# A change to a kernel

A Trainium2 kernel in Tile for eight cores. Each change is traced through the code before it is run; then its result is given, and at the end why.

## The inputs

From the reference program:

~~~python
kernel_name = 'mk_macaron_d1_jaxref_r4_4f53df'
~~~

The reference program's inputs, by name, type and shape, before any split over the cores:

~~~text
L0_attn_x: bfloat16 [8, 2048, 256]
L0_attn_Uq: bfloat16 [8, 32, 32]
L0_attn_Vq: bfloat16 [8, 32, 32]
L0_attn_bq: bfloat16 [8, 32]
L0_attn_Uk: bfloat16 [8, 32, 32]
L0_attn_Vk: bfloat16 [8, 32, 32]
L0_attn_bk: bfloat16 [8, 32]
L0_attn_Uv: bfloat16 [8, 32, 32]
L0_attn_Vv: bfloat16 [8, 32, 32]
L0_attn_bv: bfloat16 [8, 32]
L0_ffn_w_router: bfloat16 [256]
L0_ffn_W_qkv: bfloat16 [768, 256]
L0_ffn_W_out: bfloat16 [256, 256]
L0_ffn_g1: bfloat16 [256]
L0_ffn_g2: bfloat16 [256]
L0_ffn_W1: bfloat16 [682, 256]
L0_ffn_W2: bfloat16 [682, 256]
L0_ffn_W3: bfloat16 [256, 682]
~~~

## The kernel

This version passes the check below. Parts that the changes do not touch are left out, as marked.

~~~python
import numpy as np
import concourse.bass as bass
import concourse.tile as tile
from concourse import mybir
BF = mybir.dt.bfloat16
F16 = mybir.dt.float16
F32 = mybir.dt.float32
I32 = mybir.dt.int32
ACT = mybir.ActivationFunctionType
ALU = mybir.AluOpType
AX = mybir.AxisListType
P = 128
T = 2048
D = 256
NT = 16
NX = 270
ALLC = ("core_a", "core_b", "hbm")
def input_shard_spec():
    return {"L0_attn_x": (ALLC, None, None)}
def kernel(tc, ins, outs):
    Kern(tc, ins, outs).run()
class Kern:
    def __init__(self, tc, ins, outs):
        self.tc, self.nc = tc, tc.nc
        self.ins = {k[3:]: v for k, v in ins.items()}
        self.out = outs[0]
    SHARED = {"f_P16": "g0", "rv15": "g0", "f_Pb": "g1", "rvf": "g1", "ub": "g4", "f_u": "g4", "wqkv": "g5", "AmT": "g5", "tk_j1": "g6", "f_q0p": "g6", "tk_j2": "g7", "f_q1p": "g7", "xn": "g2", "hn2": "g2", "xnT": "g3", "base": "g3", "raw": "rv"}
    def st(self, shape, dt, name, bufs=None):
        return self.sb.tile(shape, dt, name=name, tag=self.SHARED.get(name, name), bufs=bufs or 1)
    def pm(self, shape, dt=F32, name="pm"):
        return self.psm.tile(shape, dt, name=name, tag="m")
    def psc(self, shape, dt=F32):
        return self.pss.tile(shape, dt, name="sc", tag="sc")
    def copy(self, dst, src, act):
        if act:
            self.nc.scalar.activation(dst, src, ACT.Copy)
        else:
            self.nc.vector.tensor_copy(out=dst, in_=src)
    def rsqrt(self, y, v, shape, tag, steps=3):
        nc = self.nc
        t = self.st(shape, F32, "rs_t" + tag, bufs=2)
        ti = self.st(shape, I32, "rs_i" + tag, bufs=2)
        nc.vector.tensor_scalar(out=ti[:], in0=v.bitcast(I32), scalar1=1, scalar2=None, op0=ALU.logical_shift_right)
        nc.vector.tensor_scalar(out=y.bitcast(I32), in0=ti[:], scalar1=-1.0, scalar2=float(0x5F3759DF), op0=ALU.mult, op1=ALU.add)
        for _ in range(steps):
            nc.vector.scalar_tensor_tensor(out=t[:], in0=y, scalar=-0.5, in1=y, op0=ALU.mult, op1=ALU.mult)
            nc.vector.tensor_tensor(out=t[:], in0=t[:], in1=v, op=ALU.mult)
            nc.vector.scalar_tensor_tensor(out=y, in0=t[:], scalar=1.5, in1=y, op0=ALU.add, op1=ALU.mult)
    def split3(self, dst, src, shape, tag, n=3):
        nc = self.nc
        r = self.st(shape, F32, "sp" + tag, bufs=2)
        cur = src
        for i in range(n):
            nc.vector.tensor_copy(out=dst(i), in_=cur)
            if i < n - 1:
                nc.vector.tensor_tensor(out=r[:], in0=cur, in1=dst(i), op=ALU.subtract)
                cur = r[:]
    def run(self):
        tc, nc = self.tc, self.nc
        with (
            tc.tile_pool(name="sb", bufs=1) as self.sb,
            tc.psum_pool(name="psm", bufs=2) as self.psm,
            tc.psum_pool(name="pss", bufs=2) as self.pss,
            tc.psum_pool(name="psa", bufs=2) as self.psa,
        ):
            self.load()
            self.stats1()
            self.stream()
            self.ffn2()
    def load(self):
        tc, nc, st, ins = self.tc, self.nc, self.st, self.ins
        x = ins["attn_x"][0].rearrange("(p t) d -> p t d", p=P)
        self.xe = xe = st([P, NT, NX], BF, "xe")
        for i in range(4):
            (nc.sync if i % 2 == 0 else nc.scalar).dma_start(out=xe[:, 4 * i : 4 * i + 4, 0:D], in_=x[:, 4 * i : 4 * i + 4, :])
        i128 = np.eye(P, dtype=np.float32)
        tri = np.triu(np.ones((P, P), np.float32), 1)
# ... lines 78 to 83 left out
        W = tbl.shape[1]
        dr = nc.inline_tensor(np.ascontiguousarray(tbl), name="ctab")
        self.ct = ct = st([P, W], F32, "ct")
        nc.sync.dma_start(out=ct[:], in_=dr[:, :])
        self.idf = ct[:, 0:P]
        self.cp, self.cp1 = ct[:, 384:385], ct[:, 385:386]
# ... lines 90 to 93 left out
        uv = st([P, 6, 2, 32], BF, "uv")
        for i, n in enumerate(("Uq", "Vq", "Uk", "Vk", "Uv", "Vv")):
            (nc.sync, nc.scalar)[i % 2].dma_start(out=uv[:, i], in_=ins["attn_" + n][:, :, :].rearrange("(c j) o r -> (j o) c r", c=2))
        bqk_b = st([P, 4], BF, "bqk_b")
        nc.sync.dma_start(out=bqk_b[:, 0:2], in_=ins["attn_bq"][:, :].rearrange("(c j) o -> (j o) c", c=2))
        nc.scalar.dma_start(out=bqk_b[:, 2:4], in_=ins["attn_bk"][:, :].rearrange("(c j) o -> (j o) c", c=2))
        self.bvb = bvb = st([P, D], BF, "bvb")
        nc.sync.dma_start(out=bvb[:], in_=ins["attn_bv"][:, :].rearrange("h o -> (h o)").partition_broadcast(P))
        gb = st([P, 4], BF, "gb")
        nc.sync.dma_start(out=gb[:, 0:2], in_=ins["ffn_g1"][:].rearrange("(c p) -> p c", p=P))
        nc.scalar.dma_start(out=gb[:, 2:4], in_=ins["ffn_g2"][:].rearrange("(c p) -> p c", p=P))
        wqkv = st([P, 6, D], BF, "wqkv")
        nc.sync.dma_start(out=wqkv[:], in_=ins["ffn_W_qkv"][:, :].rearrange("(c p) d -> p c d", p=P))
        wout = st([P, 2, D], BF, "wout")
        nc.scalar.dma_start(out=wout[:], in_=ins["ffn_W_out"][:, :].rearrange("(c p) d -> p c d", p=P))
        raw = st([P, 4608], BF, "raw")
        w12 = raw[:, 0:3072].rearrange("p (i c d) -> p i c d", i=2, c=6)
        nc.gpsimd.memset(w12[:, :, 5, :], 0.0)
        for i, n in enumerate(("ffn_W1", "ffn_W2")):
            nc.sync.dma_start(out=w12[:, i, 0:5], in_=ins[n][0:640, :].rearrange("(c p) d -> p c d", p=P))
            nc.scalar.dma_start(out=w12[0:42, i, 5], in_=ins[n][640:682, :])
        w3 = raw[:, 3072:4608].rearrange("p (c d) -> p c d", c=2)
        nc.gpsimd.memset(w3[:, :, 682:768], 0.0)
        nc.sync.dma_start(out=w3[:, :, 0:682], in_=ins["ffn_W3"][:, :].rearrange("(c p) d -> p c d", p=P))
        self.idb = st([P, P], BF, "idb")
        nc.vector.tensor_copy(out=self.idb[:], in_=self.idf)
# ... lines 120 to 151 left out
        nc.vector.scalar_tensor_tensor(out=self.thr0[:], in0=self.cp, scalar=tw[:, 0:1], in1=self.lo0[:], op0=ALU.mult, op1=ALU.add)
        ub = st([P, 6, 2, 4, 32], BF, "ub")
        for i in range(6):
            nc.gpsimd.tensor_tensor(
                out=ub[:, i], in0=uv[:, i].unsqueeze(2).to_broadcast([P, 2, 4, 32]),
                in1=blk4.unsqueeze(1).unsqueeze(3).to_broadcast([P, 2, 4, 32]), op=ALU.mult)
        self.wat = st([P, 3, 2, P], F16, "wat")
        for i in range(3):
            pt = self.pm([P, 2, P], BF)
            for c in range(2):
                nc.tensor.transpose(pt[:, c], ub[:, 2 * i, c].rearrange("p j r -> p (j r)"), self.idb[:])
            ut = st([P, 2, P], BF, "ut", bufs=2)
            nc.vector.tensor_copy(out=ut[:], in_=pt[:])
            pw = self.pm([P, 2, P])
            for c in range(2):
                nc.tensor.matmul(pw[:, c], ub[:, 2 * i + 1, c].rearrange("p j r -> p (j r)"), ut[:, c], start=True, stop=True)
            nc.vector.tensor_copy(out=self.wat[:, i], in_=pw[:])
        self.wqk = st([P, 2, 2, 16, 32], BF, "wqk")
        nc.gpsimd.memset(self.wqk[:], 0.0)
        self.wv = st([P, 2, D], BF, "wv")
        self.wo = st([P, 2, D], BF, "wo")
# ... lines 173 to 175 left out
        def ev(dst, src, mul=None):
            nonlocal k
            k += 1
            if k % 2:
                nc.scalar.activation(dst, src, ACT.Copy, scale=mul or 1.0)
            elif mul:
                nc.vector.tensor_scalar(out=dst, in0=src, scalar1=mul, scalar2=None, op0=ALU.mult)
            else:
                nc.vector.tensor_copy(out=dst, in_=src)
        def tr(dst_src):
            pt = self.pm([P, 8, P], BF)
            for j, (_, s) in enumerate(dst_src):
                nc.tensor.transpose(pt[:, j], s, self.idb[:])
            return pt
        def ffn_weights():
            for i in range(2):
                yield
                pt = tr([(0, wqkv[:, 2 * i + oc, ic * P : ic * P + P]) for ic in range(2) for oc in range(2)])
                for ic in range(2):
                    ev(self.wqk[:, i, ic, :, 0:16], pt[:, 2 * ic : 2 * ic + 2].rearrange("p a (h e) -> p (a h) e", e=16))
# ... lines 196 to 211 left out
        nc, st = self.nc, self.st
# ... lines 213 to 236 left out
    def ln_score(self, q4, mv, dot, n, tag):
        nc, st = self.nc, self.st
        ve = st([P, n], F32, "lf_ve" + tag, bufs=2)
        m, r, s = (q4[:, i, :] for i in (0, 1, 3))
        nc.vector.tensor_scalar(out=ve[:], in0=mv[:, :, 1], scalar1=1e-5, scalar2=None, op0=ALU.add)
        u = st([P, n], F32, "lf_u" + tag, bufs=2)
        nc.vector.scalar_tensor_tensor(out=u[:], in0=mv[:, :, 0], scalar=self.rc[:, 1:2], in1=dot[:], op0=ALU.mult, op1=ALU.subtract)
        self.rsqrt(r, ve[:], [P, n], tag)
        nc.vector.scalar_tensor_tensor(out=s, in0=u[:], scalar=-1.0, in1=r, op0=ALU.mult, op1=ALU.mult)
        nc.vector.tensor_copy(out=m, in_=mv[:, :, 0])
    def ln_rms(self, q4, mv, n, tag):
        nc, st = self.nc, self.st
        r, rh = q4[:, 1, :], q4[:, 2, :]
        u = st([P, n], F32, "lf_u" + tag, bufs=2)
        w = st([P, n], F32, "lf_w" + tag, bufs=2)
        nc.vector.tensor_tensor(out=w[:], in0=r, in1=r, op=ALU.mult)
        nc.vector.tensor_tensor(out=w[:], in0=w[:], in1=mv[:, :, 1], op=ALU.mult)
        nc.vector.tensor_scalar(out=w[:], in0=w[:], scalar1=1e-6, scalar2=None, op0=ALU.add)
        self.rsqrt(u[:], w[:], [P, n], tag)
        nc.vector.tensor_tensor(out=rh, in0=u[:], in1=r, op=ALU.mult)
    def stats1(self):
        nc, st = self.nc, self.st
        mv = st([P, NT, 2], F32, "mv")
        dot = st([P, NT], F32, "dot")
        self.row_stats(lambda t: self.xe[:, t, 0:D], range(NT), list(range(1, NT, 2)), mv, dot, "A")
        self.q4 = q4 = st([P, 4, NT], F32, "q4")
        self.ln_score(q4, mv, dot, NT, "A")
# ... lines 264 to 271 left out
        nc.vector.tensor_tensor(out=c[:], in0=c[:], in1=a[:], op=ALU.mult)
        self.xn = xn = st([P, NT, D], F16, "xn")
        nmc = st([P, NT], F32, "nmc")
        nc.vector.scalar_tensor_tensor(out=nmc[:], in0=q4[:, 0, :], scalar=-1.0, in1=c[:], op0=ALU.mult, op1=ALU.mult)
        def norm(t):
            if t in (3, 4, 5, 6, 7):
                nc.scalar.activation(xn[:, t], self.xe[:, t, 0:D], ACT.Identity, scale=c[:, t : t + 1], bias=nmc[:, t : t + 1])
            else:
                e = nc.vector if t in (15, 0, 1, 2) else nc.gpsimd
                e.tensor_scalar(out=xn[:, t], in0=self.xe[:, t, 0:D], scalar1=q4[:, 0, t : t + 1], scalar2=c[:, t : t + 1], op0=ALU.subtract, op1=ALU.mult)
        self.norm = norm
        self.mv = mv
    def topk(self, s, background=None):
        nc, st = self.nc, self.st
        sa = [self.psc([P, 8, P]) for _ in range(2)]
        for t in range(NT):
            nc.tensor.matmul(sa[t // 8][:, t % 8], s[:, t : t + 1].to_broadcast([P, P]), self.idf, start=True, stop=True)
        if background:
            background()
        tw, td = self.tw, self.td
        lo, thr = self.lo0, self.thr0
        for it in range(4):
            j1 = st([P, 1024], BF, "tk_j1")
            j2 = st([P, 1024], BF, "tk_j2")
            c1 = st([P, 1], F32, "tk_c1", bufs=2)
            c2 = st([P, 1], F32, "tk_c2", bufs=2)
# ... lines 298 to 303 left out
            pn = self.pm([P, 1])
            nc.tensor.matmul(pn[:], self.onesb[:], ind[:], start=True, stop=True)
            l1 = st([P, 1], F32, "tk_l1", bufs=2)
            nc.vector.scalar_tensor_tensor(out=l1[:], in0=tw[:, it : it + 1], scalar=-1.0 if it < 3 else -4.0, in1=lo[:], op0=ALU.mult, op1=ALU.add)
# ... lines 308 to 317 left out
    def scan(self, m, n):
        nc, st = self.nc, self.st
        sc = st([P, NT], BF, "px_s", bufs=2)
        nc.vector.tensor_tensor_scan(out=sc[:, 0:n], data0=self.ones16[:, 0:n], data1=m[:, 0:n], initial=0.0, op0=ALU.mult, op1=ALU.add)
        return sc
    def onehot(self, slot, name, eng):
        sel = self.st([P, NT, P], BF, name)
        for t in range(NT):
            eng[t % len(eng)].tensor_scalar(out=sel[:, t], in0=self.rowb[:], scalar1=slot[:, t : t + 1], scalar2=None, op0=ALU.is_equal)
        return sel
    def select1(self):
        nc, st = self.nc, self.st
        m = self.topk(self.q4[:, 3, :], lambda: [self.norm(t) for t in [15] + list(range(15))])
        sc = self.scan(m, 15)
        pp = self.pm([P, 3])
        nc.tensor.matmul(pp[:, 0:1], self.trib[:], sc[:, 14:15], start=True, stop=True)
        nc.tensor.matmul(pp[:, 1:2], self.trib[:], m[:, 15:16], start=True, stop=True)
        nc.tensor.matmul(pp[:, 2:3], self.onesb[:], sc[:, 14:15], start=True, stop=True)
        pf = st([P, 3], F32, "s1_pf")
        nc.vector.tensor_copy(out=pf[:], in_=pp[:])
        slot = st([P, NT], F32, "slot")
        slb = st([P, NT], BF, "slb")
        nc.vector.tensor_scalar(out=slot[:, 0:15], in0=sc[:, 0:15], scalar1=pf[:, 0:1], scalar2=None, op0=ALU.add)
        nc.vector.tensor_scalar(out=slot[:, 15:16], in0=pf[:, 1:2], scalar1=pf[:, 2:3], scalar2=1.0, op0=ALU.add, op1=ALU.add)
        mf = st([P, NT], F32, "mf")
        nc.vector.scalar_tensor_tensor(out=mf[:], in0=slot[:], scalar=128.5, in1=m[:], op0=ALU.is_lt, op1=ALU.mult)
        nc.vector.tensor_tensor(out=slb[:], in0=slot[:], in1=mf[:], op=ALU.mult)
        um = st([P, NT], F32, "um")
        nc.vector.tensor_scalar(out=um[:], in0=mf[:], scalar1=-1.0, scalar2=1.0, op0=ALU.mult, op1=ALU.add)
        self.rk = rk = st([P, 1], F32, "rk15")
        nc.vector.tensor_tensor(out=rk[:], in0=self.cp1, in1=pf[:, 1:2], op=ALU.subtract)
        nc.vector.tensor_scalar(out=rk[:], in0=rk[:], scalar1=um[:, 15:16], scalar2=mf[:, 15:16], op0=ALU.mult, op1=ALU.subtract)
        self.slot = slot
        nc.vector.tensor_tensor(out=slot[:], in0=slot[:], in1=mf[:], op=ALU.mult)
        self.slb, self.um = slb, um
        self.Am = st([P, 15, P], BF, "Am")
        self.Dm = st([P, 15, P], BF, "Dm")
        self.xnT = st([P, 2, T], F16, "xnT")
        self.QT = st([P, 2, T], F16, "QT")
        self.KT = st([P, 2, T], F16, "KT")
        self.V = st([P, NT, 8, 33], F16, "V")
        nc.gpsimd.memset(self.V[:, :, :, 32:33], 1.0)
    def perm_block(self, b):
        nc = self.nc
        n = min(4, 15 - 4 * b)
        (nc.gpsimd if b else nc.vector).tensor_tensor(
            out=self.Dm[:, 4 * b : 4 * b + n], in0=self.idb[:].unsqueeze(1).to_broadcast([P, n, P]),
            in1=self.um[:, 4 * b : 4 * b + n].unsqueeze(2).to_broadcast([P, n, P]), op=ALU.mult)
        pb = self.pm([P, 4, P])
        for j in range(n):
            nc.tensor.matmul(pb[:, j], self.slb[:, 4 * b + j : 4 * b + j + 1].to_broadcast([P, P]), self.idb[:], start=True, stop=True)
        nc.vector.tensor_scalar(out=self.Am[:, 4 * b : 4 * b + n], in0=pb[:, 0:n], scalar1=self.rk[:], scalar2=None, op0=ALU.is_equal)
    def permute(self, b, c, act):
        nc = self.nc
        n = min(4, 15 - 4 * b)
        pt = self.pm([P, 4, P])
        cs = slice(c * P, c * P + P)
        nc.tensor.matmul(pt[:, 0:n], self.xn[:, 15, cs], self.Am[:, 4 * b : 4 * b + n], start=True, stop=False, skip_group_check=True)
        for j in range(n):
            nc.tensor.matmul(pt[:, j], self.xn[:, 4 * b + j, cs], self.Dm[:, 4 * b + j], start=False, stop=j == n - 1, skip_group_check=True)
        self.copy(self.xnT[:, c, 512 * b : 512 * b + n * P].rearrange("p (a e) -> p a e", e=P), pt[:, 0:n], act)
    def proj_qk(self, i, c, s0, s1, act):
        nc = self.nc
        dst = (self.QT, self.KT)[i]
        pq = self.pm([P, 512])
        nc.tensor.matmul(pq[:, 0 : s1 - s0], self.wat[:, i, c], self.xnT[:, c, s0:s1], start=True, stop=True)
        b = self.bqk[:, 2 * i + c : 2 * i + c + 1]
        if act:
            nc.scalar.activation(dst[:, c, s0:s1], pq[:, 0 : s1 - s0], ACT.Identity, bias=b)
        else:
            nc.vector.tensor_scalar(out=dst[:, c, s0:s1], in0=pq[:, 0 : s1 - s0], scalar1=b, scalar2=None, op0=ALU.add)
    def proj_v(self, c, t0, n, act):
        nc = self.nc
        pv = self.pm([P, 4, P])
        for j in range(n):
            t = t0 + j
            nc.tensor.matmul(pv[:, j], self.xnT[:, c, t * P : t * P + P], self.wat[:, 2, c], start=True, stop=True)
        self.copy(self.V[:, t0 : t0 + n, 4 * c : 4 * c + 4, 0:32], pv[:, 0:n].rearrange("p t (h e) -> p t h e", e=32), act)
    def stream(self):
        nc, st = self.nc, self.st
        self.mv2 = st([P, NT, 2], F32, "mv2")
        self.dot2 = st([P, NT], F32, "dot2")
        self.q42 = st([P, 4, NT], F32, "q42")
        self.xe2 = st([P, NT, NX], F16, "xe2")
        self.x2 = st([P, NT, D], F32, "x2")
        self.tid = st([P, NT], F32, "tid")
        self.part = {}
        self.acc = {}
        self.pend = []
        self.select1()
        first = [(0, 0), (0, 1), (1, 0), (1, 1), (0, 2), (0, 3), (1, 2), (1, 3)] + [(2, hp) for hp in range(4)]
        rest = [(3, hp) for hp in range(4)]
        lead = [(0, 0, kt) for kt in range(15)]
        units = [(qb, hp, kt) for qb, hp in first[1:] for kt in range(15)]
        late = [(qb, hp, 15) for qb, hp in sorted(first)] + [(qb, hp, kt) for qb, hp in rest for kt in range(NT)]
        for b in range(4):
            n = min(4, 15 - 4 * b)
            self.perm_block(b)
            self.permute(b, 0, False)
            self.proj_qk(1, 0, 512 * b, 512 * b + n * P, b == 0)
            if b == 0:
                self.proj_qk(0, 0, 0, 512, False)
            self.proj_v(0, 4 * b, n, False)
            for u in lead[4 * b : 4 * b + 4]:
                self.unit(u)
        side = self.side_early()
        n = 0
        for i, u in enumerate(units):
            self.unit(u)
            n -= 1
            if n <= 0:
                n = next(side, 1000)
        for _ in side:
            pass
        side = self.side_late()
        for u in late:
            self.unit(u)
            next(side, None)
        for _ in side:
            pass
        self.unit(None)
    def unit(self, u):
        nc, st = self.nc, self.st
        if u:
            qb, hp, kt = u
            ps = self.psc([P, 2, 512])
            for hh in range(2):
                h = 2 * hp + hh
                rg = slice(32 * (h % 4), 32 * (h % 4) + 32)
                nc.tensor.matmul(ps[:, hh], self.KT[rg, h // 4, kt * P : kt * P + P], self.QT[rg, h // 4, qb * 512 : qb * 512 + 512], start=True, stop=True)
            pt = st([P, 2, 512], BF, "pt", bufs=4)
            exp = nc.scalar.activation(pt[:], ps[:], ACT.Exp, scale=float(1.0 / np.sqrt(32.0)))
            self.pend.append((u, pt))
        while len(self.pend) > (2 if u else 0):
            (qb, hp, kt), pt = self.pend.pop(0)
            early = qb < 3
            first = kt == 0 or (early and kt == 15)
            last = kt == 15 or (early and kt == 14)
            if first:
                self.acc[qb, hp] = self.psa.tile([P, 2, 4, 33], F32, name="acc", tag="acc")
            a = self.acc[qb, hp]
            for hh in range(2):
                for q in range(4):
                    nc.tensor.matmul(a[:, hh, q], pt[:, hh, q * P : q * P + P], self.V[:, kt, 2 * hp + hh], start=first and hh == 0 and q == 0, stop=last, skip_group_check=True)
            if last and kt == 14:
                pa = self.part[qb, hp] = st([P, 2, 4, 33], F32, "part%d%d" % (qb, hp))
                nc.vector.tensor_copy(out=pa[:], in_=a[:])
            elif last:
                self.finish_pair(qb, hp, a)
    def finish_pair(self, qb, hp, a):
        nc, st = self.nc, self.st
        v = a
        if (qb, hp) in self.part:
            v = self.part[qb, hp]
            nc.vector.tensor_tensor(out=v[:], in0=a[:], in1=v[:], op=ALU.add)
        v = v[:].rearrange("p h q e -> p q h e")
        rc = st([P, 4, 2], F32, "oa_rc", bufs=2)
        nc.vector.reciprocal(out=rc[:], in_=v[:, :, :, 32])
        on = st([P, 4, 2, 32], F32, "oa_n", bufs=2)
        nc.vector.tensor_tensor(out=on[:], in0=v[:, :, :, 0:32], in1=rc[:].unsqueeze(3).to_broadcast([P, 4, 2, 32]), op=ALU.mult)
        dst = self.x2[:, 4 * qb : 4 * qb + 4, 64 * hp : 64 * hp + 64]
        nc.vector.tensor_tensor(out=dst, in0=dst, in1=on[:].rearrange("p j h e -> p j (h e)"), op=ALU.add)
        if hp == 3:
            self.finish_block(qb)
    def side_early(self):
        nc, st = self.nc, self.st
        self.proj_qk(0, 0, 512, 1024, False)
        yield 1
        for b in range(4):
            n = min(4, 15 - 4 * b)
            self.permute(b, 1, False)
            yield 1
            self.proj_qk(1, 1, 512 * b, 512 * b + n * P, False)
            yield 1
            if b < 2:
                self.proj_qk(0, 1, 512 * b, 512 * b + 512, False)
                yield 1
            self.proj_v(1, 4 * b, n, False)
            yield 1
        for c in range(2):
            for b in (2, 3):
                self.proj_qk(0, c, 512 * b, min(512 * b + 512, 1920), False)
                yield 1
        q4 = self.q4
        self.ln_rms(q4, self.mv, NT, "A")
        self.split3(lambda i: self.xe[:, :, 256 + 4 * i : 260 + 4 * i].rearrange("p t q -> p q t"), q4[:], [P, 4, NT], "A")
        yield 1
        self.sel = self.onehot(self.slot, "sel", [nc.gpsimd])
        yield 1
        for _ in self.ffn1():
            yield 3
        for t in range(8):
            self.residual(t)
            yield 1
    def side_late(self):
        nc, st = self.nc, self.st
        for t in range(8, 15):
            self.residual(t)
            yield
        pr = self.pm([P, P])
        nc.tensor.matmul(pr[:], self.rk[:].to_broadcast([P, P]), self.idf, start=True, stop=True)
        rkb = st([P, P], BF, "rkb")
        nc.vector.tensor_copy(out=rkb[:], in_=pr[:])
        yield
        self.AmT = st([P, 15, P], BF, "AmT")
        for t in range(15):
            nc.gpsimd.tensor_scalar(out=self.AmT[:, t], in0=rkb[:], scalar1=self.slot[:, t : t + 1], scalar2=None, op0=ALU.is_equal)
            yield
    def gather(self, sel, xe, ncol):
        nc = self.nc
        pg = self.pm([P, ncol])
        for t in range(NT):
            nc.tensor.matmul(pg[:], sel[:, t], xe[:, t, 0:ncol], start=t == 0, stop=t == NT - 1)
        return pg
    def two(self, dst, src, prec, scale=None):
        nc = self.nc
        if prec:
            if scale is None:
                nc.vector.tensor_copy(out=dst[:, 0], in_=src)
                nc.vector.tensor_tensor(out=dst[:, 1], in0=src, in1=dst[:, 0], op=ALU.subtract)
            else:
                nc.vector.tensor_scalar(out=dst[:, 0], in0=src, scalar1=scale, scalar2=None, op0=ALU.mult)
                nc.vector.scalar_tensor_tensor(out=dst[:, 1], in0=src, scalar=scale, in1=dst[:, 0], op0=ALU.mult, op1=ALU.subtract)
        else:
            nc.scalar.activation(dst[:, 0], src, ACT.Copy, scale=scale if scale is not None else 1.0)
    def trans2(self, src, prec, scales):
        nc, st = self.nc, self.st
        dst = st([P, 2, 2, P], BF, "tr2", bufs=2)
        pt = self.pm([P, 2, P], F32 if prec else BF)
        for c in range(2):
            nc.tensor.transpose(pt[:, c], src[:, c * P : c * P + P], self.idf if prec else self.idb[:])
        if scales is None:
            self.two(dst[:].rearrange("p h c s -> p h (c s)"), pt[:].rearrange("p c s -> p (c s)"), prec)
        else:
            for c in range(2):
                self.two(dst[:, :, c], pt[:, c], prec, scales[c])
        return dst
    def rows(self, pg):
        nc, st = self.nc, self.st
        xg = st([P, NX], F32, "xg")
        nc.vector.tensor_copy(out=xg[:], in_=pg[:])
        qs = st([P, 4], F32, "qs")
        nc.vector.tensor_reduce(out=qs[:], in_=xg[:, 256:268].rearrange("p (i q) -> p q i", q=4), axis=AX.X, op=ALU.add)
        xs = st([P, D], F32, "f_xs")
        nc.vector.tensor_scalar(out=xs[:], in0=xg[:, 0:D], scalar1=qs[:, 0:1], scalar2=qs[:, 1:2], op0=ALU.subtract, op1=ALU.mult)
        return xg, qs, xs
    def ffn(self, xs, hT, s, prec):
        nc, st = self.nc, self.st
# ... lines 566 to 568 left out
        pb = self.pm([P, P])
        nc.tensor.matmul(pb[:], s.to_broadcast([P, P]), self.idf, start=True, stop=True)
        mk = st([P, 2, P], BF, "f_mk")
        nc.vector.tensor_scalar(out=mk[:, 0], in0=pb[:], scalar1=s, scalar2=-30000.0, op0=ALU.is_lt, op1=ALU.mult)
# ... lines 573 to 576 left out
        for i in range(2):
            pq = self.pm([P, 4, P])
            for oc in range(4):
                for n, (ic, h) in enumerate(ops):
                    nc.tensor.matmul(pq[:, oc], self.wqk[:, i, ic].rearrange("p a e -> p (a e)")[:, oc * P : oc * P + P], hT[:, h, ic], start=n == 0, stop=n == len(ops) - 1)
            q = st([P, 4, P], dt, "f_q%d%s" % (i, tg))
            if i == 0:
                nc.vector.tensor_scalar(out=q[:], in0=pq[:], scalar1=0.25, scalar2=None, op0=ALU.mult)
            else:
                self.copy(q[:], pq[:], not prec)
            qk.append(q)
            yield
        qT, kT = qk
        pv = self.pm([P, D])
        for n, (ic, h) in enumerate(ops):
            nc.tensor.matmul(pv[:], hT[:, h, ic], self.wv[:, ic], start=n == 0, stop=n == len(ops) - 1)
        if prec:
            v17 = st([P, 2, 16, 17], F16, "f_v16")
            nc.gpsimd.memset(v17[:, 0, :, 16:17], 1.0)
            nc.gpsimd.memset(v17[:, 1, :, 16:17], 0.0)
            src = pv[:].rearrange("p (h e) -> p h e", e=16)
            nc.vector.tensor_copy(out=v17[:, 0, :, 0:16], in_=src)
            nc.vector.tensor_tensor(out=v17[:, 1, :, 0:16], in0=src, in1=v17[:, 0, :, 0:16], op=ALU.subtract)
        else:
            v17 = st([P, 1, 16, 17], BF, "f_vb")
            nc.gpsimd.memset(v17[:, 0, :, 16:17], 1.0)
            nc.scalar.activation(v17[:, 0, :, 0:16], pv[:].rearrange("p (h e) -> p h e", e=16), ACT.Copy)
        yield
        def scores(j0, which, extra):
            if prec:
                ps = [self.pm([P, 4, P]) for _ in range(2)]
            else:
                t = self.psc([P, 2, 4, P])
                ps = [t[:, 0], t[:, 1]]
            rgs = [slice(32 * (j0 + i), 32 * (j0 + i) + 32) for i in range(2)]
            for i in range(2):
                nc.tensor.matmul(ps[i][:] if prec else ps[i], self.idb[:], mk[:, which].unsqueeze(1).to_broadcast([P, 4, P]), start=True, stop=False, skip_group_check=True)
            if extra is not None:
                for i in range(2):
                    nc.tensor.matmul(ps[i][:] if prec else ps[i], self.onesb[rgs[i], :], extra[rgs[i]], start=False, stop=False, skip_group_check=True)
            a, b = (qT, kT) if which == 0 else (kT, qT)
            for c in range(4):
                for i in range(2):
                    nc.tensor.matmul(ps[i][:, c], a[rgs[i], c], b[rgs[i], c], start=False, stop=c == 3, skip_group_check=True)
            return ps if prec else t
        mx = st([P, 4, 32], BF, "f_mx")
        nc.gpsimd.memset(mx[:], 0.0)
        for j0 in (0, 2):
            ps = scores(j0, 0, None)
            if prec:
                for i in range(2):
                    nc.vector.tensor_reduce(out=mx[:, j0 + i, 0:4], in_=ps[i][:], axis=AX.X, op=ALU.max)
            else:
                nc.vector.tensor_reduce(out=mx[:, j0 : j0 + 2, 0:4], in_=ps[:], axis=AX.X, op=ALU.max)
            yield
        pmx = self.pm([P, P], BF)
# ... lines 633 to 636 left out
        PT = st([P, 2, 4, 4, P], F16, "f_P16") if prec else st([P, 1, 4, 4, P], BF, "f_Pb")
        for j0 in (0, 2):
            ps = scores(j0, 1, mT)
            if prec:
                for i in range(2):
                    pf32 = st([P, 4, P], F32, "f_P32", bufs=2)
                    nc.scalar.activation(pf32[:], ps[i][:], ACT.Exp)
                    nc.vector.tensor_copy(out=PT[:, 0, j0 + i], in_=pf32[:])
                    nc.vector.tensor_tensor(out=PT[:, 1, j0 + i], in0=pf32[:], in1=PT[:, 0, j0 + i], op=ALU.subtract)
            else:
                nc.scalar.activation(PT[:, 0, j0 : j0 + 2], ps[:], ACT.Exp)
            yield
        po = self.pm([P, 16, 17])
        pairs = [(0, 0), (0, 1), (1, 0)] if prec else [(0, 0)]
        for h in range(16):
            for n, (a, b) in enumerate(pairs):
                nc.tensor.matmul(po[:, h], PT[:, a, h % 4, h // 4], v17[:, b, h], start=n == 0, stop=n == len(pairs) - 1)
        rcp = st([P, 16], F32, "f_rc")
        nc.vector.reciprocal(out=rcp[:], in_=po[:, :, 16])
# ... lines 656 to 659 left out
        pa = self.pm([P, D])
        for n, (ic, h) in enumerate(ops):
            nc.tensor.matmul(pa[:], oT[:, h, ic], self.wo[:, ic], start=n == 0, stop=n == len(ops) - 1)
        self.y = y = st([P, D], F32, "f_y")
        nc.vector.tensor_tensor(out=y[:], in0=pa[:], in1=xs, op=ALU.add)
# ... lines 665 to 674 left out
        yield
        u = st([P, 2, 6, P], BF, "f_u")
        for k in range(2):
            oc0, oc1 = 3 * k, 3 * k + 3
            ab = []
            for i in range(2):
                pab = self.pm([P, 3, P])
                for oc in range(oc0, oc1):
                    for n, (ic, h) in enumerate(ops):
                        nc.tensor.matmul(pab[:, oc - oc0], self.w12t[:, i, ic, oc * P : oc * P + P], hT[:, h, ic], start=n == 0, stop=n == len(ops) - 1)
                ab.append(pab)
            yield
            th = st([P, 3, P], F32, "f_th", bufs=2)
            nc.scalar.activation(th[:], ab[0][:], ACT.Tanh, scale=0.5)
            nc.vector.scalar_tensor_tensor(out=th[:], in0=th[:], scalar=1.0, in1=ab[0][:], op0=ALU.add, op1=ALU.mult)
            if prec:
                nc.vector.tensor_tensor(out=th[:], in0=th[:], in1=ab[1][:], op=ALU.mult)
                nc.gpsimd.tensor_copy(out=u[:, 0, oc0:oc1], in_=th[:])
                nc.gpsimd.tensor_tensor(out=u[:, 1, oc0:oc1], in0=th[:], in1=u[:, 0, oc0:oc1], op=ALU.subtract)
            else:
                nc.vector.tensor_tensor(out=u[:, 0, oc0:oc1], in0=th[:], in1=ab[1][:], op=ALU.mult)
            yield
        pf = self.pm([P, D])
        ops = [(oc, h) for oc in range(6) for h in hl]
        for n, (oc, h) in enumerate(ops):
            nc.tensor.matmul(pf[:], u[:, h, oc], self.w3t[:, oc], start=n == 0, stop=n == len(ops) - 1)
        nc.vector.tensor_tensor(out=y[:], in0=pf[:], in1=y[:], op=ALU.add)
        yield
    def ffn1(self):
        nc, st = self.nc, self.st
        yield from self.ffn_weights()
        pg = self.gather(self.sel, self.xe, NX)
        xg, qs, xs = self.rows(pg)
        yield
        h0 = st([P, D], F32, "f_h0")
        nc.vector.tensor_scalar(out=h0[:], in0=xg[:, 0:D], scalar1=qs[:, 0:1], scalar2=qs[:, 2:3], op0=ALU.subtract, op1=ALU.mult)
        hT = self.trans2(h0[:], True, [self.g[:, c : c + 1] for c in range(2)])
        yield
        yield from self.ffn(xs[:], hT, qs[:, 3:4], True)
        y = self.y
        x1 = self.x2[:, 15, :]
        nc.vector.scalar_tensor_tensor(out=x1, in0=y[:], scalar=0.5, in1=xg[:, 0:D], op0=ALU.mult, op1=ALU.add)
        nc.vector.scalar_tensor_tensor(out=self.tid[:, 15:16], in0=xg[:, 268:269], scalar=16.0, in1=xg[:, 269:270], op0=ALU.mult, op1=ALU.add)
        bs = st([P, 6], F32, "bs", bufs=4)
        mv = st([P, 2], F32, "mvs")
        nc.vector.bn_stats(out=bs[:], in_=x1)
        nc.vector.bn_aggr(out=mv[:], in_=bs[:])
        rr = st([P, 1], F32, "rrs")
        nc.vector.tensor_scalar(out=mv[:, 1:2], in0=mv[:, 1:2], scalar1=1e-5, scalar2=None, op0=ALU.add)
        self.rsqrt(rr[:], mv[:, 1:2], [P, 1], "f")
        xl = st([P, D], F16, "xl")
        nc.vector.tensor_scalar(out=xl[:], in0=x1, scalar1=mv[:, 0:1], scalar2=rr[:], op0=ALU.subtract, op1=ALU.mult)
        yield
        pt = self.pm([P, 2, P])
        idh = st([P, P], F16, "idh")
        nc.vector.tensor_copy(out=idh[:], in_=self.idf)
        for c in range(2):
            nc.tensor.matmul(pt[:, c], xl[:, c * P : c * P + P], idh[:], start=True, stop=True)
        nc.vector.tensor_copy(out=self.xnT[:, :, 1920:2048], in_=pt[:])
        nc.vector.tensor_tensor(out=x1, in0=x1, in1=self.bvb[:], op=ALU.add)
        yield
        for c in range(2):
            for i in (1, 0):
                self.proj_qk(i, c, 1920, 2048, False)
            self.proj_v(c, 15, 1, False)
            yield
    def residual(self, t):
        nc, st = self.nc, self.st
        pg = self.pm([P, NX])
        nc.tensor.matmul(pg[:], self.Dm[:, t], self.xe[:, t], start=True, stop=False)
        nc.tensor.matmul(pg[:], self.Am[:, t], self.xe[:, 15], start=False, stop=True)
        st8 = st([P, 16], F32, "r_st", bufs=2)
        nc.vector.tensor_reduce(out=st8[:, 0:4], in_=pg[:, 256:268].rearrange("p (i q) -> p q i", q=4), axis=AX.X, op=ALU.add)
        nc.vector.tensor_scalar(out=st8[:, 4:5], in0=st8[:, 1:2], scalar1=0.5, scalar2=1.0, op0=ALU.mult, op1=ALU.add)
        nc.vector.scalar_tensor_tensor(out=st8[:, 5:6], in0=st8[:, 0:1], scalar=-0.5, in1=st8[:, 1:2], op0=ALU.mult, op1=ALU.mult)
        nc.vector.tensor_scalar(out=self.x2[:, t], in0=pg[:, 0:D], scalar1=st8[:, 4:5], scalar2=st8[:, 5:6], op0=ALU.mult, op1=ALU.add)
        nc.vector.tensor_scalar(out=st8[:, 6:7], in0=pg[:, 268:269], scalar1=16.0, scalar2=None, op0=ALU.mult)
        nc.vector.tensor_tensor(out=self.tid[:, t : t + 1], in0=st8[:, 6:7], in1=pg[:, 269:270], op=ALU.add)
        nc.gpsimd.tensor_tensor(out=self.x2[:, t], in0=self.x2[:, t], in1=self.bvb[:], op=ALU.add)
    def finish_block(self, qb):
        nc, st = self.nc, self.st
        ts = slice(4 * qb, 4 * qb + 4)
        tail = qb == 3
        if qb == 0:
            self.hn2 = st([P, NT, D], BF, "hn2")
            self.base = st([P, NT, D], BF, "base")
        self.row_stats(lambda t: self.x2[:, t], range(4 * qb, 4 * qb + 4), [13, 15] if tail else [], self.mv2, self.dot2, "B")
        q, mv = self.q42[:, :, ts], self.mv2[:, ts]
        self.ln_score(q, mv, self.dot2[:, ts], 4, "B")
        if tail:
            self.m2 = self.topk(self.q42[:, 3, :])
        self.ln_rms(q, mv, 4, "B")
        for t in range(4 * qb, 4 * qb + 4):
            nc.gpsimd.tensor_scalar(out=self.hn2[:, t], in0=self.x2[:, t], scalar1=self.q42[:, 0, t : t + 1], scalar2=self.q42[:, 2, t : t + 1], op0=ALU.subtract, op1=ALU.mult)
        self.split3(lambda i: self.xe2[:, ts, 256 + 4 * i : 260 + 4 * i].rearrange("p t q -> p q t"), q, [P, 4, 4], "B")
        ii = st([P, 3, 4], I32, "fb_i", bufs=2)
        nc.vector.tensor_copy(out=ii[:, 0], in_=self.tid[:, ts])
        nc.vector.tensor_scalar(out=ii[:, 1], in0=ii[:, 0], scalar1=4, scalar2=None, op0=ALU.logical_shift_right)
        nc.vector.tensor_scalar(out=ii[:, 2], in0=ii[:, 0], scalar1=15, scalar2=None, op0=ALU.bitwise_and)
        nc.vector.tensor_copy(out=self.xe2[:, ts, 268:270].rearrange("p t q -> p q t"), in_=ii[:, 1:3])
        ab = st([P, 2, 4], F32, "fb_ab", bufs=2)
        nc.vector.tensor_scalar(out=ab[:, 0], in0=q[:, 1], scalar1=0.5, scalar2=1.0, op0=ALU.mult, op1=ALU.add)
        nc.vector.scalar_tensor_tensor(out=ab[:, 1], in0=q[:, 0], scalar=-0.5, in1=q[:, 1], op0=ALU.mult, op1=ALU.mult)
        for j in range(4):
            t = 4 * qb + j
            nc.gpsimd.tensor_copy(out=self.xe2[:, t, 0:D], in_=self.x2[:, t])
            nc.vector.tensor_scalar(out=self.base[:, t], in0=self.x2[:, t], scalar1=ab[:, 0, j : j + 1], scalar2=ab[:, 1, j : j + 1], op0=ALU.mult, op1=ALU.add)
        n = 3 if tail else 4
        rv = self.exchange(self.base[:, 4 * qb : 4 * qb + n], [P, n, D], "rv")
        o = self.out[:, :, :].rearrange("r (p t) d -> p r t d", p=P)
        nc.sync.dma_start(out=o[:, :, 4 * qb : 4 * qb + n, :], in_=rv[:])
    def exchange(self, src, shape, tag):
        tc = self.tc
        rv = self.st([P, 8] + list(shape[1:]), BF, tag)
        with tc.collective(replica_groups=[list(range(8))], shared_outs=[rv[:]], sems=1) as cc:
            (sem,) = cc.sems
            inc = cc.remote_dma_broadcast_einops(rv[:], src, remote_sem=sem, repeat="R p n f -> S p R n f")
            cc.wait_inc(sem, inc, acquire=[rv[:]])
        return rv
    def scatter(self, rv, j, tag):
        tc, nc, st = self.tc, self.nc, self.st
        ids = st([P, 8], I32, tag + "_id")
        for r in range(8):
            nc.vector.tensor_scalar(out=ids[:, r : r + 1], in0=rv[:, r, j, 256:258].bitcast(I32), scalar1=float(T * r), scalar2=None, op0=ALU.add)
        flat = self.out[:, :, :].rearrange("b t d -> (b t) d")
        for r in range(8):
            d = nc.gpsimd.indirect_dma_start(
                out=flat, out_offset=bass.IndirectOffsetOnAxis(ap=ids[:, r : r + 1], axis=0),
                in_=rv[:, r, j, 0:D], in_offset=None)
            d = d.ins if hasattr(d, "ins") else d.inst
            tc.declare_no_dep(d, group=tag, reason="the cores' rows are disjoint")
            tc.add_to_no_dep_group(tag, d)
    def ffn2(self):
        nc, st = self.nc, self.st
        m = self.m2
        sc = self.scan(m, 16)
        pp = self.pm([P, 1])
        nc.tensor.matmul(pp[:], self.trib[:], sc[:, 15:16], start=True, stop=True)
        slot = st([P, NT], F32, "slot2")
        nc.vector.scalar_tensor_tensor(out=slot[:], in0=sc[:], scalar=pp[:, 0:1], in1=m[:], op0=ALU.add, op1=ALU.mult)
        sel = self.onehot(slot, "sel", [nc.vector])
        ph = self.pm([P, 2, P])
        for c in range(2):
            for t in range(NT):
                nc.tensor.matmul(ph[:, c], self.hn2[:, t, c * P : c * P + P], sel[:, t], start=t == 0, stop=t == NT - 1)
        hT = st([P, 2, 2, P], BF, "tr2", bufs=2)
        for c in range(2):
            nc.scalar.activation(hT[:, 0, c], ph[:, c], ACT.Copy, scale=self.g[:, c : c + 1])
        pg = self.gather(sel, self.xe2, NX)
        xg, qs, xs = self.rows(pg)
        for _ in self.ffn(xs[:], hT, qs[:, 3:4], False):
            pass
        y = self.y
# ... lines 828 to 834 left out
        for t in range(15):
            nc.tensor.matmul(p15[:], self.AmT[:, t], self.base[:, t], start=t == 0, stop=t == 14)
        nc.scalar.activation(r15[:, 0, 0:D], p15[:], ACT.Copy)
        nc.gpsimd.memset(r15[:, 0, 256:258], 0.0)
        nc.gpsimd.tensor_copy(out=r15[:, 1, 0:D], in_=self.base[:, 15])
        nc.vector.tensor_copy(out=r15[:, 1, 256:258].bitcast(I32), in_=self.tid[:, 15:16])
        rv = self.exchange(r15[:], [P, 2, 258], "rv15")
        o = self.out[:, :, :].rearrange("r (p t) d -> p r t d", p=P)
        nc.sync.dma_start(out=o[:, :, 15, :], in_=rv[:, :, 0, 0:D])
        self.scatter(rv, 1, "s15")
        rf = self.exchange(fin[:], [P, 1, 258], "rvf")
        self.scatter(rf, 0, "fin")
~~~

## The check

Each version is built for the chip and then run in the instruction-level simulator with its race detector on. The run must end, and the outputs must be finite and agree with the reference within bounds. A version can fail by a data race, a semaphore race, a deadlock, NaN or inf, wrong values, a read of memory that it has not written, or a refusal by the build. The simulator fills memory that was never written with NaN and refuses most reads of bytes that still belong to an earlier tile. Tile gives a tile its slot at its first write; tiles of one tag take their slots in the order in which the code first writes them, while other ready work may be reordered; a deadlock over slots is found when the kernel is built.

## Change 1, to the kernel above

~~~diff
--- before.py
+++ after.py
@@ -24,7 +24,7 @@
         self.tc, self.nc = tc, tc.nc
         self.ins = {k[3:]: v for k, v in ins.items()}
         self.out = outs[0]
-    SHARED = {"f_P16": "g0", "rv15": "g0", "f_Pb": "g1", "rvf": "g1", "ub": "g4", "f_u": "g4", "wqkv": "g5", "AmT": "g5", "tk_j1": "g6", "f_q0p": "g6", "tk_j2": "g7", "f_q1p": "g7", "xn": "g2", "hn2": "g2", "xnT": "g3", "base": "g3", "raw": "rv"}
+    SHARED = {"f_P16": "g0", "rv15": "g0", "f_Pb": "g1", "rvf": "g1", "ub": "g4", "f_u": "g4", "wqkv": "g5", "AmT": "g5", "tk_j1": "g6", "f_q0p": "g6", "tk_j2": "g7", "f_q1p": "g7", "xn": "g2", "hn2": "g2", "xnT": "g3", "base": "g3", "raw": "rv", "f_h0": "g8", "f_h2p": "g8"}
     def st(self, shape, dt, name, bufs=None):
         return self.sb.tile(shape, dt, name=name, tag=self.SHARED.get(name, name), bufs=bufs or 1)
     def pm(self, shape, dt=F32, name="pm"):
@@ -405,11 +405,14 @@
         self.acc = {}
         self.pend = []
         self.select1()
-        first = [(0, 0), (0, 1), (1, 0), (1, 1), (0, 2), (0, 3), (1, 2), (1, 3)] + [(2, hp) for hp in range(4)]
-        rest = [(3, hp) for hp in range(4)]
+        self.pad = {}
         lead = [(0, 0, kt) for kt in range(15)]
-        units = [(qb, hp, kt) for qb, hp in first[1:] for kt in range(15)]
-        late = [(qb, hp, 15) for qb, hp in sorted(first)] + [(qb, hp, kt) for qb, hp in rest for kt in range(NT)]
+        units = [(0, 1, kt) for kt in range(15)]
+        for qb, c in ((1, 0), (0, 1), (1, 1), (2, 0), (2, 1)):
+            units += [(qb, 2 * c + i, kt) for i in range(2) for kt in range(15)]
+        for n, qb in ((135, 0), (154, 1)):
+            units[n:n] = [(qb, hp, 15) for hp in range(4)]
+        late = [(3, 0, kt) for kt in range(NT)] + [(2, hp, 15) for hp in range(4)] + [(3, hp, kt) for hp in range(1, 4) for kt in range(NT)]
         for b in range(4):
             n = min(4, 15 - 4 * b)
             self.perm_block(b)
@@ -417,6 +420,7 @@
             self.proj_qk(1, 0, 512 * b, 512 * b + n * P, b == 0)
             if b == 0:
                 self.proj_qk(0, 0, 0, 512, False)
+                self.pad_q(0, 0)
             self.proj_v(0, 4 * b, n, False)
             for u in lead[4 * b : 4 * b + 4]:
                 self.unit(u)
@@ -436,6 +440,16 @@
         for _ in side:
             pass
         self.unit(None)
+    def pad_q(self, qb, c):
+        nc = self.nc
+        n = len(self.pad)
+        z = self.st([P, 4, 512], F16, "qz%d" % (n % 3))
+        if n < 3:
+            nc.gpsimd.memset(z[:], 0.0)
+        for j in range(4):
+            rg = slice(32 * j, 32 * j + 32)
+            nc.vector.tensor_copy(out=z[rg, j], in_=self.QT[rg, c, 512 * qb : 512 * qb + 512])
+        self.pad[qb, c] = z
     def unit(self, u):
         nc, st = self.nc, self.st
         if u:
@@ -443,6 +457,9 @@
             ps = self.psc([P, 2, 512])
             for hh in range(2):
                 h = 2 * hp + hh
+                if not (kt == 15 and qb < 3):
+                    nc.tensor.matmul(ps[:, hh], self.KT[:, h // 4, kt * P : kt * P + P], self.pad[qb, h // 4][:, h % 4], start=True, stop=True)
+                    continue
                 rg = slice(32 * (h % 4), 32 * (h % 4) + 32)
                 nc.tensor.matmul(ps[:, hh], self.KT[rg, h // 4, kt * P : kt * P + P], self.QT[rg, h // 4, qb * 512 : qb * 512 + 512], start=True, stop=True)
             pt = st([P, 2, 512], BF, "pt", bufs=4)
@@ -481,39 +498,53 @@
             self.finish_block(qb)
     def side_early(self):
         nc, st = self.nc, self.st
+        n = lambda b: min(4, 15 - 4 * b)
         self.proj_qk(0, 0, 512, 1024, False)
         yield 1
+        self.pad_q(1, 0)
+        self.permute(0, 1, False)
+        yield 1
+        self.permute(1, 1, False)
+        yield 1
+        self.proj_qk(0, 1, 0, 512, False)
+        yield 1
         for b in range(4):
-            n = min(4, 15 - 4 * b)
-            self.permute(b, 1, False)
+            if b < 2:
+                self.permute(b + 2, 1, False)
+                yield 1
+            self.proj_qk(1, 1, 512 * b, 512 * b + n(b) * P, False)
             yield 1
-            self.proj_qk(1, 1, 512 * b, 512 * b + n * P, False)
+            self.proj_v(1, 4 * b, n(b), False)
             yield 1
-            if b < 2:
-                self.proj_qk(0, 1, 512 * b, 512 * b + 512, False)
-                yield 1
-            self.proj_v(1, 4 * b, n, False)
+            if b == 0:
+                self.pad_q(0, 1)
+        for qb, c in ((1, 1), (2, 0), (2, 1)):
+            self.proj_qk(0, c, 512 * qb, 512 * qb + 512, False)
             yield 1
-        for c in range(2):
-            for b in (2, 3):
-                self.proj_qk(0, c, 512 * b, min(512 * b + 512, 1920), False)
-                yield 1
         q4 = self.q4
         self.ln_rms(q4, self.mv, NT, "A")
         self.split3(lambda i: self.xe[:, :, 256 + 4 * i : 260 + 4 * i].rearrange("p t q -> p q t"), q4[:], [P, 4, NT], "A")
         yield 1
         self.sel = self.onehot(self.slot, "sel", [nc.gpsimd])
         yield 1
-        for _ in self.ffn1():
-            yield 3
-        for t in range(8):
+        for i, _ in enumerate(self.ffn1()):
+            if i == 12:
+                self.pad_q(1, 1)
+            if i == 24:
+                self.pad_q(2, 0)
+            yield 2
+        for c in range(2):
+            self.proj_qk(0, c, 1536, 2048, False)
+            yield 2
+        self.pad_q(2, 1)
+        for t in range(15):
             self.residual(t)
-            yield 1
+            yield 2
+        self.pad_q(3, 0)
+        yield 2
     def side_late(self):
         nc, st = self.nc, self.st
-        for t in range(8, 15):
-            self.residual(t)
-            yield
+        self.pad_q(3, 1)
         pr = self.pm([P, P])
         nc.tensor.matmul(pr[:], self.rk[:].to_broadcast([P, P]), self.idf, start=True, stop=True)
         rkb = st([P, P], BF, "rkb")
@@ -734,8 +765,7 @@
         nc.vector.tensor_tensor(out=x1, in0=x1, in1=self.bvb[:], op=ALU.add)
         yield
         for c in range(2):
-            for i in (1, 0):
-                self.proj_qk(i, c, 1920, 2048, False)
+            self.proj_qk(1, c, 1920, 2048, False)
             self.proj_v(c, 15, 1, False)
             yield
     def residual(self, t):
@@ -780,9 +810,11 @@
             nc.gpsimd.tensor_copy(out=self.xe2[:, t, 0:D], in_=self.x2[:, t])
             nc.vector.tensor_scalar(out=self.base[:, t], in0=self.x2[:, t], scalar1=ab[:, 0, j : j + 1], scalar2=ab[:, 1, j : j + 1], op0=ALU.mult, op1=ALU.add)
         n = 3 if tail else 4
-        rv = self.exchange(self.base[:, 4 * qb : 4 * qb + n], [P, n, D], "rv")
         o = self.out[:, :, :].rearrange("r (p t) d -> p r t d", p=P)
-        nc.sync.dma_start(out=o[:, :, 4 * qb : 4 * qb + n, :], in_=rv[:])
+        for i in range(0, n, 2):
+            t0, t1 = 4 * qb + i, 4 * qb + min(i + 2, n)
+            rv = self.exchange(self.base[:, t0:t1], [P, t1 - t0, D], "rv")
+            nc.sync.dma_start(out=o[:, :, t0:t1, :], in_=rv[:])
     def exchange(self, src, shape, tag):
         tc = self.tc
         rv = self.st([P, 8] + list(shape[1:]), BF, tag)
~~~

### Trace

1. Hunks, in order.
 - SHARED: `f_h0` and `f_h2p` now share tag `g8`.
 - `stream`: new `self.pad`, reordered `units` and `late`; `pad_q(0, 0)` runs at b == 0.
 - `pad_q`: tiles `qz0`, `qz1`, `qz2`, each [P, 4, 512] F16 (4 KiB per partition), `bufs` 1; gpsimd memset, four vector copies.
 - `unit`: score matmuls contract over all 128 partitions, with `self.pad[qb, c][:, h % 4]` as moving operand.
 - `side_early` and `side_late`: reordered; all 15 residuals go early; five `pad_q` calls in `side_early` (one at each `i == 12` / `i == 24`) and one in `side_late`.
 - `ffn1`: the Q projection of columns 1920:2048 moves out.
 - `finish_block`: exchanges in groups of two rows, tag `rv`.

2. Tag `g8`. The printed code writes `f_h0` in `ffn1` and reads it in `trans2` just after. `f_h2p` lies in lines left out (in `ffn`), so its order cannot be checked; no fault shows in print.

3. Order of `units`. Before the inserts: (0,1) at 0-14, (1, hp 0-1) at 15-44, (0, hp 2-3) at 45-74, (1, hp 2-3) at 75-104, (2, hp 0-1) at 105-134, (2, hp 2-3) at 135-164. Insert at 135 puts (0, hp, 15) at 135-138; insert at 154 puts (1, hp, 15) at 154-157, exactly between (2,2) at 139-153 and (2,3) at 158-172. No accumulation group is split, so `acc` with two buffers keeps its order.

4. Is each pad entry present when first looked up? `pad_q(0, 0)` precedes the lead units. The side generator is first resumed after unit 0; `pad_q(1, 0)` runs in the second segment, after unit 1, ahead of unit 15. `pad_q(0, 1)` runs at the resume after `proj_v(1, 0, ...)`, after unit 7, ahead of unit 45; it reads QT c 1 columns 0:512, projected after unit 3 from xnT filled by `permute(0, 1)`. `ffn1` starts after unit 19 and steps every two units, so `i == 12` falls after unit 43 and `i == 24` after unit 67, ahead of 75 and 105. That last one needs at least 25 yields from `ffn1`. The visible ones are 2 + 13 + 4 = 19, plus at least 2 from `ffn_weights`; the rest lie in lines left out, so the count cannot be completed and no fault is claimed.

5. Do slots come free in order? `n % 3` gives (0,0) qz0, (1,0) qz1, (0,1) qz2, (1,1) qz0, (2,0) qz1, (2,1) qz2, (3,0) qz0, (3,1) qz1. (1,1) is written after unit 43; the last reader of (0,0) is unit 14. (2,0) is written after unit 67; the last reader of (1,0) is unit 44. (2,1) comes after two projections past `ffn1`; with 28 yields that is after unit 79, later than unit 74, the last reader of (0,1). (3,0) then comes after unit 109, later than unit 104. (3,1) is in `side_late`, after every (2, hp 0-1) unit with kt below 15; units with kt == 15 and qb < 3 take the `rg` path on QT and read no pad. With that count, no cycle over slots appears.

6. What does each tile contain? `z = self.st([P, 4, 512], F16, "qz%d" % (n % 3))` is a fresh tile on every call. The memset is guarded by `if n < 3`. The copies write only `z[rg, j]`, 32 partitions for each j. Thus for n = 0, 1, 2 all 128 partitions by 4 by 512 are written: zeros first, then the diagonal blocks.

7. For n = 3, pad (1,1) in slot qz0: j = 0 writes partitions 0-31, j = 1 writes 32-63, j = 2 writes 64-95, j = 3 writes 96-127. In each j column block 96 of 128 partitions receive no write under this tile. The first reader is unit (1, 2, 0), index 75: h = 4, `self.pad[1, 1][:, 0]`, a moving operand over all 128 partitions, so partitions 32-127 of block 0 are read. Who wrote them? Only the memset for tile (0,0), the earlier tile of tag `qz0`. Physically they hold zeros, so the arithmetic would be right: 0 times KT rows of the other heads adds nothing.

8. Does any line close that? A pass needs those bytes to count as this tile's. The tile is a new `tile()` of the same tag, and its slot is handed over at the first write, the copy into `z[0:32, 0]`. Nothing later writes the off-diagonal blocks: no memset for n at or above 3, and no other line writes `self.pad` entries. Under the check's rule, most reads of bytes that still belong to an earlier tile are refused. The read at unit 75 is such a read, on every schedule. The same recurs for (2,0), (2,1), (3,0) and (3,1).

9. Remaining operands. The widened matmul reads `self.KT[:, h // 4, kt * P : ...]`, 128 rows of F16 against F16, output one 512-column fp32 bank: legal by the Trainium skill's page PSUM, where one matmul output fits one bank. For kt up to 14 KT columns are below 1920 and written by `proj_qk(1, ...)` across both halves: c 0 in the lead loop, c 1 after units 5 to 12, ahead of unit 45. The zero rows also need finite KT, which holds.

10. QT columns 1920:2048 are now made by `proj_qk(0, c, 1536, 2048, False)` after `ffn1` wrote `xnT[:, :, 1920:2048]`; that call precedes `pad_q(3, 0)`. KT columns 1920:2048 and V tile 15 come at the end of `ffn1`, ahead of unit 135. Residuals 0-3 must precede the first `finish_pair(0, ...)` near unit 137; with 28 yields they fall at units 79-85. They close.

11. `finish_block(0)` creates `base` over xnT (g3) and `hn2` over xn (g2); xnT's last readers are the 1536:2048 projections, traced earlier. The exchange loop gives n = 4 two pairs, n = 3 a pair and a single: shapes [P, 8, 2, 256] and [P, 8, 1, 256]. The tag `rv` has one buffer, each tile drained by its `dma_start` before reuse, and the DMA is a tracked access. Columns t0:t1 match on both sides.

12. Space: the pads add 12 KiB; `rv` shrinks from 16 KiB to the 9 KiB of `raw`; g8 may drop 1 KiB. Net about 4 KiB; the total cannot be formed from the printed lines.

13. Weighing: the one fault certain from printed lines is the full-partition read of a recycled `qz` tile with only its diagonal quarter written. The yield count and the space total are open but no printed line makes either fail. The forecast is a refusal at the matmul of unit (1, 2, 0), as a read of bytes still belonging to an earlier tile.

Verdict before the run: it reads memory that it has not written, or goes out of bounds (chance of passing: 8 in 100).

### Result

The version read memory that it had not written, or went out of bounds.

~~~text
concourse.bass_interp.WorkerFailure: Worker process crashed during simulation: 1 (exit code 1), 2 (exit code 1), 3 (exit code 1), 4 (exit code 1), 5 (exit code 1), 6 (exit code 1), 7 (exit code 1), 8 (exit code 1)
Worker 1 raised RuntimeError: Attempt to read data for sbuf tensor qz0_1651 (id: 237) accessed memory that's potentially conflicting with
- qz0_551 (line 29, id: 159)
(The other workers' errors are in this exception's `raised`, and on stderr.)
~~~

## Trying a fix

Steps 7 and 8 found this fault: `qz0_1651` is the tile for pad (1,1), and `qz0_551`, made on line 29 in `st`, is the one for pad (0,0). Clearing every new tile supplies the missing bytes, and also mends the later tiles of `qz0`, `qz1` and `qz2`.

~~~diff
--- before.py
+++ after.py
@@ -445,6 +445,5 @@
         n = len(self.pad)
         z = self.st([P, 4, 512], F16, "qz%d" % (n % 3))
-        if n < 3:
-            nc.gpsimd.memset(z[:], 0.0)
+        nc.gpsimd.memset(z[:], 0.0)
         for j in range(4):
             rg = slice(32 * j, 32 * j + 32)
~~~

Each tile's first write becomes a full memset, so no block is left to its predecessor, and Tile orders the copies after it. No space is added, and no tile is kept alive across pads, so the uncounted yields of `ffn1` cannot let one pad overwrite another. Five more Pool memsets wait for slots. The residuals' order and the paired exchanges over `rv` ran little or not at all before the crash; a hidden fault there is the main risk. Chance of passing: 84 in 100.

The patched version passed the check.

The run confirms that clearing every `qz` tile closes the refused read; the patched version was not run on a chip. The patch satisfies the ownership rule, but by the printed code the pads hold the same values with or without it, so it only quiets the check. It gives up clearing each slot only once: five later pads now wait for a full Pool memset before their copies. The reordered residuals and the paired exchanges passed in the same run, but no run tested either alone.

## Why change 1 failed

The deciding rule is the check's own: most reads of bytes that still belong to an earlier tile are refused, whatever value they hold. Before the change, no pad was read at all. The score matmul took `self.KT[rg, ...]` and `self.QT[rg, ...]`, 32 partitions that the projections had written.

Only the checker objects. Each `qz` tag has one slot and one shape, and every refill overwrites the same diagonal blocks, so the old zeros would still be there on a chip (not run).

The trace in hindsight. Steps 6 to 8 decided it. Step 1 is false in "five `pad_q` calls in `side_early`": there are six, for (1,0), (0,1), (1,1), (2,0), (2,1) and (3,0). These counts recompute: 19 visible `ffn1` yields, units 75, 135 and 154, and, if `g8` saves 1 KiB, 4 KiB net growth.

Step 4 left the partly unprinted `ffn1` yield count open, and steps 5 and 10 took it as 28; steps 2 and 12 left `f_h2p` and the space total open. Because the failing run reached the simulator, space and build-time slot cycles did not stop that version. The patched version, which changes only when the pads are cleared, shows that the order of units, pads and residuals, the sharing of `g8` and the split exchanges satisfy the check together.

To carry over. When a zero-padded buffer is cleared only on its first uses, check whether later uses keep the same tile object or request a new tile of the tag. For most reads, a new tile needs every byte that they touch written under it, even where the slot still holds the right zeros.
